# A change to a kernel

A Trainium2 kernel in raw Bass. Each change is traced through the code before it is run; then its result is given, and at the end why.

## The inputs

The reference program's inputs, by name, type and shape:

~~~text
L0_attn_x: float32 [2, 512, 256]
L0_attn_qkv_w: float32 [3072, 256]
L0_attn_qkv_b: float32 [3072]
L0_attn_out_w: float32 [256, 2048]
L0_attn_out_b: float32 [256]
L0_attn_sinks: float32 [32]
L0_ffn_ln1_w: float32 [256]
L0_ffn_wq: float32 [256, 2048]
L0_ffn_wk: float32 [256, 512]
L0_ffn_wv: float32 [256, 512]
L0_ffn_wo: float32 [2048, 256]
L0_ffn_ln2_w: float32 [256]
L0_ffn_gate_w: float32 [256, 8]
L0_ffn_w1: float32 [8, 256, 1024]
L0_ffn_w2: float32 [8, 1024, 256]
L0_ffn_w3: float32 [8, 256, 1024]
L0_c: float32 [2, 256]
L0_wmod: float32 [256, 1536]
~~~

## The kernel

This version passes the check below. Parts that the changes do not touch are left out, as marked.

~~~python
from contextlib import ExitStack
import concourse.bass as bass
from concourse import mybir
F32 = mybir.dt.float32
F32R = mybir.dt.float32r
U32 = mybir.dt.uint32
I32 = mybir.dt.int32
ALU = mybir.AluOpType
ACT = mybir.ActivationFunctionType
P = 128
BATCH, SEQ, D = 2, 512, 256
NT = BATCH * SEQ // P
TB = SEQ // P
KC = D // P
HD = 64
HALF = HD // 2
NKV, QM = 8, 4
HQ = QM * HD
QKV = HQ + 2 * HD
NE, FF = 8, 1024
NF = FF // P
EW = 2 * KC * FF + NF * D
EV = EW // 2
TP = 320
XT = -(-TP // P)
MAXP = 2 * NT * P // TP + NE
MAXT = ((MAXP + 1) * TP + XT * P + P - 1) // P - 2
NPC = 8
PC = EW // NPC
# ... lines 30 to 32 left out
NMOD = 6 * D
SEGU = NKV * TB
NU = 4 * SEGU
# ... lines 36 to 38 left out
def windowed(u):
    return u < 2 * SEGU
# ... lines 41 to 47 left out
def ahead(u):
    quad, m = divmod(u, QUAD)
    if u % SEGU in (15, 18):
        return ("f", 2 * (u // SEGU + 1) + (u % SEGU == 18), 0)
# ... lines 52 to 55 left out
    for first, part in ((0, 2), (3, 3), (9, 4), (12, 5)):
        if m in (first, first + 1):
            g = 4 * quad + part
            return ("q", g, m - first) if g < NG else None
# ... lines 60 to 91 left out
def turns(u):
    return 0 <= u < NU and ahead(u) is not None and ahead(u)[2] == 1 and ahead(u)[:2] in TURN
def build(nc, x, w_attn, wo_attn, b_attn, outb, sinks, w_ffn, wo_ffn, ln1, ln2, gate, w_moe,
          cT, wmod, rope_cos, rope_sin, mask_win, mask_causal, ident, expert_ids, before, xg, yg, out):
# ... lines 96 to 98 left out
    with ctx:
        def sb(name, shape, dt=F32):
            return ctx.enter_context(nc.sbuf_tensor(name, shape, dt))
# ... lines 102 to 104 left out
        def sem(name):
            return ctx.enter_context(nc.semaphore(name))
# ... lines 107 to 109 left out
        outb_b = sb("outb_b", [P, D])
        ln1_b = sb("ln1_b", [P, D])
        ln2_b = sb("ln2_b", [P, D])
        ids = sb("ids", [P, NE])
        modb = sb("modb", [P, BATCH, NMOD])
        xN = sb("xN", [P, NT, D])
        yN = sb("yN", [P, NT, D])
        hb = sb("hb", [P, TB, D])
        hTh = sb("hTh", [P, KC, NT * P], F32R)
        hTl = sb("hTl", [P, KC, NT * P], F32R)
        sq = sb("sq", [P, D])
# ... lines 121 to 149 left out
        woraw = sb_att("woraw", [P, 2 * D])
# ... lines 151 to 154 left out
        woh = sb_att("woh", [P, 2, 2 * D], F32R)
        wol = sb_att("wol", [P, 2, 2 * D], F32R)
# ... lines 157 to 181 left out
        hb2 = sb("hb2", [P, TB, D])
        second = sb("second", [P, NT, D])
# ... lines 184 to 191 left out
        topi = sb("topi", [P, NT, 8], U32)
        topf = sb("topf", [P, NT, 8])
        tops = sb("tops", [P, NT])
        topr = sb("topr", [P, NT])
        topw = sb("topw", [P, NT, 2])
        cc = sb("cc", [P, 2, NT, NE])
        picked = sb("picked", [P, NT, NE])
        before_s = sb("before_s", [P, P])
        runs = sb("runs", [P, 4, 4 + NT, NE])
        slotf = sb("slotf", [P, NT, NE])
        chosen = sb("chosen", [P, 2, NT, NE])
        slotr = sb("slotr", [P, 2 * NT])
        slots = sb("slots", [P, 2 * NT], U32)
        slots_out = sb("slots_out", [P, 2 * NT], U32)
        order = sb("order", [P, 2, NT])
        share = sb("share", [P, 2, NT])
        bound = sb("bound", [P, NT])
        above = sb("above", [P, NE, NT])
        ntil = sb("ntil", [P, NE])
        bases = sb("bases", [P, 4, 4 + NE])
        base_i = sb("base_i", [P, NE + 1], I32)
        wgt_hi = [sb(f"wgt_hi{i}", [P, EW], F32R) for i in range(2)]
        wgt_lo = [sb(f"wgt_lo{i}", [P, EW], F32R) for i in range(2)]
        fh, fl = (wgt_lo[1][:, i * NT * D:(i + 1) * NT * D].rearrange("p (t d) -> p t d", t=NT) for i in range(2))
        sel = wgt_hi[1][:, 0:NT * TP].rearrange("p (t n) -> p t n", t=NT)
        mrawV = sb("mrawV", [P, EV])
        mrawB = sb("mrawB", [P, EV])
        xin = sb("xin", [P, XT, D])
        iota = xin[:, :, :].rearrange("p j d -> p (j d)")[:, 0:TP]
        relu_s = sb("relu_s", [P, 2, TP])
        gated = sb("gated", [P, 2, TP])
        ysbT = sb("ysbT", [P, KC, TP])
        ysb = modb[:, 0, 0:XT * D].rearrange("p (j d) -> p j d", d=D)
        NR = 4
        xTh, xTl = (a[:, :, :].rearrange("p k n -> p (k n)")[:, 0:KC * TP].rearrange("p (k n) -> p k n", k=KC)
                    for a in (hTh, hTl))
        gTh, gTl = (a[:, :, :].rearrange("p k n -> p (k n)")[:, KC * TP:(KC + NR) * TP].rearrange("p (r n) -> p r n", r=NR)
                    for a in (hTh, hTl))
        def raw_piece(q):
            at = q % (NPC // 2) * PC
            return (mrawV if q < NPC // 2 else mrawB)[:, at:at + PC]
        def bank(name):
# ... lines 234 to 239 left out
        psU, psGt, psD, psTr = psS, psX, [psO, psP], psY
# ... lines 241 to 247 left out
        ld_k = sem("ld_k")
        ld_t = sem("ld_t")
        ld_i = sem("ld_i")
        ld_wq = sem("ld_wq")
        ld_wkv = sem("ld_wkv")
        ld_wo = sem("ld_wo")
        ld_q = sem("ld_q")
        ld_kt = sem("ld_kt")
        st_out = sem("st_out_of_stage")
        st_k = sem("st_k0")
        ld_e = [sem(f"ld_e{q}") for q in range(NPC)]
        ld_xg = sem("ld_xg")
        ld_g = [[sem(f"ld_g{i}_{t}") for t in range(NT)] for i in range(2)]
        ld_before = sem("ld_before")
        v_sel = sem("v_sel")
        a_fh = sem("a_fh")
        g_fl = sem("g_fl")
        g_iota = sem("g_iota")
# ... lines 266 to 271 stand in the diff
        v_mod = sem("v_mod")
        v_gate = sem("v_gate")
        v_stat = sem("v_stat")
        v_aggr = sem("v_aggr")
        v_var = sem("v_var")
        v_h = sem("v_h")
        v_htl = sem("v_htl")
        v_pj = sem("v_pj")
        v_k0 = sem("v_k0")
        v_max = sem("v_max")
        v_den = sem("v_den")
        v_rden = sem("v_rden")
        v_pl = sem("v_pl")
        v_os = sem("v_os")
        v_ye = sem("v_ye")
        v_u = sem("v_u")
        v_lmax = sem("v_lmax")
        v_pick = sem("v_pick")
        v_slot = sem("v_slot")
# ... lines 291 to 332 left out
        w_hi = sem("w_hi")
        w_lo = sem("w_lo")
        s_x = sem("s_x")
        a_x = sem("a_x")
        v_x = sem("v_x")
        m_up = sem("m_up")
        m_gate = sem("m_gate")
        m_relu = sem("m_relu")
        m_g = sem("m_g")
        m_gh = sem("m_gh")
        m_gl = sem("m_gl")
        m_dn = sem("m_dn")
        a_yd = sem("a_yd")
        v_yd = sem("v_yd")
        s_yt = sem("s_yt")
        a_yo = sem("a_yo")
        v_yo = sem("v_yo")
        block = ctx.enter_context(nc.Block())
        def wait(eng, signal, value):
            if value > 0:
                eng.wait_ge(signal, value)
        def apart(eng):
# ... lines 355 to 362 stand in the diff
                    one(e, i)
        @block.sync
        def _(sp):
            def load_wq(g):
                wait(sp, g_wq, g)
                w = (w_attn if g < NG // 2 else w_ffn)[g % NKV].rearrange("p (k c) -> p k c", k=KC)
                for k in range(KC):
                    for r in range(2):
                        dst = wqraw[:, k, r * P:(r + 1) * P]
                        if g < NG // 2:
                            src = w[:, k, 0:HQ].rearrange("p (h r d) -> p h r d", h=QM, r=2)[:, :, r, :]
                            dst = dst.rearrange("p (h d) -> p h d", h=QM)
                        else:
                            src = w[:, k, r * P:(r + 1) * P]
                        sp.dma_start(dst, src).then_inc(ld_wq, 16)
            def load_wkv(quad, which):
                wait(sp, g_wkv, 2 * quad + which)
                four = (w_attn if quad < NQUAD // 2 else w_ffn)[4 * (quad % 2):4 * (quad % 2) + 4]
                for k in range(KC):
                    at = k * QKV + HQ + which * HD
                    for r in range(2):
                        src = four[:, :, at + r * HALF:at + (r + 1) * HALF].rearrange("g p d -> p g d")
# ... lines 385 to 445 left out
            def load_expert(e, pieces):
                gone = 0 if e == 0 else NPC if e == 1 else NPC * first_pass_of(sp, e - 1) + NPC
                for q in pieces:
                    if e == 1:
                        sp.wait_ge(w_lo, q + 1)
                    elif e > 1:
                        sp.wait_ge(w_lo, gone - NPC + q + 1)
# ... lines 453 to 557 left out
                    load_wo(g + 3)
                if m == 12:
                    if more:
                        place(g + 4)
                    if quad + 2 < NQUAD:
                        load_wkv(quad + 2, 1)
                if m == 14 and more:
                    store_q(g + 5)
                    load_wq(g + 7)
                    load_wo(g + 4)
            for u in range(NU):
                if u < 2 * SEGU - QUAD // 2:
                    step_window(u)
                else:
                    step_causal(u)
            sp.wait_ge(s_Y, NU)
            sp.dma_start(before_s[:, :], before).then_inc(ld_before, 16)
            load_expert(0, range(NPC))
# ... lines 576 to 585 stand in the diff
            sp.wait_ge(st_res, 16 * NT)
        @block.gpsimd
        def _(pool):
            G = nc.gpsimd
            GA, GB = modb[:, :, 2 * D:3 * D], modb[:, :, 5 * D:6 * D]
            gsign = cB[:, :, :].rearrange("p n q -> p (n q)").rearrange("p (b d) -> p b d", b=BATCH)
            done = [0]
            def link(ins):
                done[0] += 1
                ins.then_inc(g_seq, 1)
                pool.wait_ge(g_seq, done[0])
            def gate_rows(m, piece):
                if piece == 0:
                    link(G.tensor_scalar(gsign, m, 0.0, 2.0, ALU.is_ge, ALU.mult))
                elif piece == 1:
                    link(G.tensor_scalar(gsign, gsign, 1.0, None, ALU.subtract))
                elif piece == 2:
                    link(G.tensor_tensor(m, m, gsign, ALU.mult))
# ... lines 604 to 607 left out
            def low_wq(g):
                pool.wait_ge(a_wqh, g + 1)
                apart(pool)
                G.tensor_tensor(wql[:, g % 2, :, :], wqraw[:, :, :], wqh[:, g % 2, :, :], ALU.subtract).then_inc(g_wq, 1)
            def low_wkv(quad, which):
                pool.wait_ge(a_wkvh, 2 * quad + which + 1)
                apart(pool)
                G.tensor_tensor(wkvl[:, which, :, :], wkvraw[:, :, :], wkvh[:, which, :, :], ALU.subtract).then_inc(g_wkv, 1)
            def low_wo(g):
                pool.wait_ge(a_woh, g + 1)
                apart(pool)
# ... lines 619 to 631 left out
            def rope_sum(pair):
                pool.wait_ge(v_pj, ITEM[pair + (1,)])
                apart(pool)
                G.tensor_tensor(tmp[:, 0, :], tmp[:, 0, :], tmp[:, 1, :], ALU.subtract).then_inc(r_sum, 1)
                G.tensor_tensor(tmp[:, 2, :], tmp[:, 2, :], tmp[:, 3, :], ALU.add).then_inc(r_sum, 1)
            def rope_low(pair):
                n = TURN[pair]
                for r in range(2):
                    pool.wait_ge(a_rh, 2 * n - 1 + r)
                    apart(pool)
                    G.tensor_tensor(st[:, 1, r, :], tmp[:, 2 * r, :], st[:, 0, r, :], ALU.subtract).then_inc(g_pl, 1)
            def out_low(u):
                pool.wait_ge(a_oh, u + 1)
                apart(pool)
                G.tensor_tensor(ol[:, u % 2, :], oS[:, u % 2, :], oh[:, u % 2, :], ALU.subtract).then_inc(g_ol, 1)
            def spread(u):
                pool.wait_ge(v_rden, u + 1)
                wait(pool, s_rx, u)
                apart(pool)
                G.tensor_copy(rdenx[:, :].rearrange("p (h d) -> p h d", h=QM),
                              rden[:, u % 4, :].unsqueeze(2).broadcast_to([P, QM, HD])).then_inc(g_rx, 1)
            def residual(t):
                pool.wait_ge(v_ye, t + 1)
                apart(pool)
                link(G.tensor_tensor(yN[:, t, :], yN[:, t, :], GA[:, t // TB, :], ALU.mult))
                G.tensor_tensor(xN[:, t, :], xN[:, t, :], yN[:, t, :], ALU.add).then_inc(g_x, 1)
            def step(u):
                seg, r = divmod(u, SEGU)
                if 0 <= u - 4 < NU:
                    out_low(u - 4)
                if seg in (1, 2) and 3 <= r < 3 + TB:
                    residual(TB * (seg - 1) + r - 3)
                if turns(u - 1):
                    rope_low(ahead(u - 1)[:2])
                if u < NU:
                    low_weights(u)
                if turns(u):
# ... lines 669 to 674 stand in the diff
            pads = vpad[:, :, :, :, 0:8 * HD].rearrange("p a c t (g x) -> p (a c t) g x", x=2 * HD)[:, :, :, 0:HD]
            G.memset(pads.bitcast(F32), 0.0)
            G.memset(vpad[:, :, :, :, 8 * HD:9 * HD].rearrange("p a c t x -> p (a c t) x").bitcast(F32), 0.0).then_inc(g_pad, 1)
            low_wq(0)
            low_wkv(0, 0)
            rope_low(("q", 0))
            low_wkv(0, 1)
            low_wq(1)
            low_wo(0)
            rope_sum(("q", 1))
            rope_low(("q", 1))
            low_wkv(1, 0)
            low_wq(2)
            for u in range(NU + 5):
                step(u)
            pool.wait_ge(s_Y, NU)
            link(G.tensor_copy(iota[:, 0:NE], ids[:, :]))
            n = NE
            while n < TP:
                m = min(2 * n, TP)
                last = G.tensor_scalar(iota[:, n:m], iota[:, 0:m - n], float(n), None, ALU.add)
                if m < TP:
                    link(last)
                else:
                    last.then_inc(g_iota, 1)
                n = m
            for t in range(NT):
                pool.wait_ge(a_fh, t + 1)
                apart(pool)
                G.tensor_tensor(fl[:, t, :], rows_of(t), fh[:, t, :], ALU.subtract).then_inc(g_fl, 1)
            for q in range(NPC - 2):
                pool.wait_ge(w_hi, q + 1)
                apart(pool)
# ... lines 708 to 722 stand in the diff
                    G.indirect_dma_start(rows_of(t) if i == 0 else second[:, t, :], None, yg[:, :],
                                         bass.IndirectOffsetOnAxis(ap=slots_out[:, n:n + 1], axis=0))\
                     .then_inc(ld_g[i][t], 16)
        @block.tensor
        def _(pe):
            mm = nc.tensor.matmul
            turn = nc.tensor.transpose
            def modulation(n):
                c, b = n // BATCH, n % BATCH
                if b == 0:
                    pe.wait_ge(ld_c, 32) if c == 0 else pe.wait_ge(ld_m, 16)
                wait(pe, v_mod, n - 1)
                for k in range(KC):
                    last = mm(psS[n % 2][:, :], cB[:, k * BATCH + b, :], wmod_s[:, k, c * 512:(c + 1) * 512],
                              start=(k == 0), stop=(k == KC - 1))
                last.then_inc(s_mod, 1)
            def turn_trig():
                pe.wait_ge(ld_i, 16)
# ... lines 741 to 855 left out
            def out_project(u):
                seg, t, g = u // SEGU, u % TB, u // TB
# ... lines 858 to 860 left out
                first = g % NKV == 0 and t % 2 == 0
                if first:
                    wait(pe, v_ye, TB * (seg - 1) + t + 2)
                n = 0
                for i in range(2):
                    for a, w in ((oh, woh), (ol, woh), (oh, wol)):
                        last = mm(psY[t // 2][:, t % 2 * D:(t % 2 + 1) * D], a[:, u % 2, i * P:(i + 1) * P],
                                  w[:, g % 2, i * D:(i + 1) * D], start=(first and n == 0),
# ... lines 869 to 891 left out
            def step_causal(u):
# ... lines 893 to 900 left out
                if u == 2 * SEGU:
# ... lines 902 to 944 left out
            for u in range(NU + 5):
                if u < 2 * SEGU:
# ... lines 947 to 980 left out
            def turn_tokens(i):
                pe.wait_ge(ld_xg, 16 * i)
                wait(pe, a_yo, i)
                wait(pe, v_yo, i)
                for k in range(KC):
                    for j in range(XT):
                        last = nc.tensor.transpose(psTr[k][:, j * P:(j + 1) * P], xin[:, j, k * P:(k + 1) * P], idn[:, :])
                last.then_inc(s_x, 1)
            def hidden(e, m, f, ps):
                hi, lo = wgt_hi[e % 2], wgt_lo[e % 2]
                n = 0
                for k in range(KC):
                    at = (m * KC + k) * FF + f * P
                    for w, a in ((hi, xTh), (hi, xTl), (lo, xTh)):
                        n += 1
                        last = mm(ps[f % 2][:, 0:TP], w[:, at:at + P], a[:, k, :], start=(n == 1), stop=(n == 3 * KC))
                return last
            def turn_output(i):
                pe.wait_ge(a_yd, i + 1)
                pe.wait_ge(v_yd, i + 1)
                for j in range(XT):
                    at = min(j * P, TP - P)
                    for m in range(KC):
                        last = nc.tensor.transpose(psTr[j // 2][:, (j % 2 * KC + m) * P:(j % 2 * KC + m + 1) * P],
                                                   ysbT[:, m, at:at + P], idn[:, :])
                last.then_inc(s_yt, 1)
            def down(e, i, f):
                pe.wait_ge(m_gl, NF * i + f + 1)
                hi, lo = wgt_hi[e % 2], wgt_lo[e % 2]
                for m in range(KC):
                    at = 2 * KC * FF + f * D + m * P
                    for n, (w, a) in enumerate(((hi, gTh), (hi, gTl), (lo, gTh))):
# ... lines 1013 to 1022 stand in the diff
                apart(pe)
            def one(e, i):
                pe.wait_ge(v_x, i + 1)
                for f in range(NF):
                    if f > 1:
                        pe.wait_ge(m_relu, NF * i + f - 1)
                    hidden(e, 0, f, psU).then_inc(m_up, 1)
                    if f > 1:
                        pe.wait_ge(m_g, NF * i + f - 1)
                    hidden(e, 1, f, psGt).then_inc(m_gate, 1)
                    if f == 0:
                        turn_output(i)
                    else:
# ... lines 1036 to 1041 stand in the diff
            pe.wait_ge(v_slot, 1)
            for m in range(KC):
                last = mm(psD[m][:, 0:TP], idn[:, :], hb[:, 0:2, :].rearrange("p t d -> p (t d)")[:, 0:TP],
                          start=True, stop=True)
            last.then_inc(m_dn, 1)
            for t in range(NT):
                pe.wait_ge(v_sel, t + 1)
                pe.wait_ge(g_fl, t + 1)
                for k in range(KC):
                    for n, a in enumerate((fh, fl)):
                        last = mm(psTr[k][:, 0:TP], a[:, t, k * P:(k + 1) * P], sel[:, t, :],
                                  start=(t == 0 and n == 0), stop=(t == NT - 1 and n == 1))
            last.then_inc(s_x, 1)
            experts(pe, begin, one)
            turn_output(first_pass_of(pe, NE))
        @block.scalar
        def _(act):
            copy = lambda o, i: nc.scalar.activation(o, i, ACT.Copy)
            def root(n, b):
                act.wait_ge(v_var, n + 1)
                at = slice(0, NT) if b is None else slice(b * TB, (b + 1) * TB)
                nc.scalar.activation(sd[:, at], vare[:, at], ACT.Sqrt).then_inc(a_root, 1)
            def high(item):
# ... lines 1065 to 1067 left out
                if kind == "f":
                    at = index % TB * 2 * P
                    copy(hTh[:, :, at:at + 2 * P], ps[:, :].rearrange("p (k n) -> p k n", k=KC)).then_inc(a_pj, 1)
                elif kind == "v":
# ... lines 1072 to 1076 left out
                    copy(dst, ps[:, 0:4 * HD].rearrange("p (g d) -> p g d", g=4)).then_inc(a_pj, 1)
                else:
                    if part == 0:
                        act.wait_ge(st_out, OUT[PAIR[kind, index] - 1])
                    copy(st[:, 0, part, :], ps[:, :]).then_inc(a_pj, 1)
# ... lines 1082 to 1088 left out
            def sink_exp(u):
                act.wait_ge(v_es, u + 1)
                wait(act, v_den, u - 3)
                nc.scalar.activation(esink[:, u % 4, :], esin[:, u % 4, :], ACT.Exp).then_inc(a_es, 1)
            def probs_hi(u, k):
                kt = KT[u] + k + 1
                act.wait_ge(s_X, kt)
                wait(act, s_PV, kt - 2)
                copy(pTh[:, kt % 2, :], psX[kt % 2][:, :]).then_inc(a_ph, 1)
            def scale_of(u):
                act.wait_ge(s_rx, u + 1)
                wait(act, v_os, u - 1)
                copy(rS[:, u % 2, :], psO[:, 2 * P:4 * P]).then_inc(a_rx, 1)
            def out_hi(u):
                act.wait_ge(v_os, u + 1)
                wait(act, s_Y, u - 1)
                copy(oh[:, u % 2, :], oS[:, u % 2, :]).then_inc(a_oh, 1)
            squared = [0]
# ... lines 1107 to 1113 stand in the diff
                squared[0] += 1
                nc.scalar.activation(sq[:, :], yN[:, t, :], ACT.Square, accum_out=ssq[:, t:t + 1]).then_inc(a_sq, 1)
            def clear(i):
# ... lines 1117 to 1128 stand in the diff
                    if r in (10, 11):
                        for i in range(2):
                            n = TB * (seg - 1) + 2 * (r - 10) + i
                            square(n, (v_u, n + 1))
                    if r == 12:
                        root(2 * seg, b)
                if seg == 3:
                    if r in (5, 6):
                        for i in range(2):
                            t = 2 * (r - 5) + i
                            square(t, (v_ye, 2 * TB + t + 1))
                    if r == 9:
                        root(5, b)
                if seg == 4 and r in (2, 4):
                    for i in range(2):
                        square(TB + r - 2 + i, (v_ye, 3 * TB + r - 1 + i))
            def high_wq(g):
                act.wait_ge(ld_wq, 64 * (g + 1))
                if g >= 2:
                    act.wait_ge(s_pj, ITEM["q", g - 2, 1])
                copy(wqh[:, g % 2, :, :], wqraw[:, :, :]).then_inc(a_wqh, 1)
            def high_wkv(quad, which):
# ... lines 1151 to 1153 left out
                copy(wkvh[:, which, :, :], wkvraw[:, :, :]).then_inc(a_wkvh, 1)
            def high_wo(g):
# ... lines 1156 to 1158 left out
                copy(woh[:, g % 2, :], woraw[:, :]).then_inc(a_woh, 1)
# ... lines 1160 to 1171 left out
            def rope_high(pair):
# ... lines 1173 to 1175 left out
                for r in range(2):
                    act.wait_ge(r_sum, 2 * n - 1 + r)
                    copy(st[:, 0, r, :], tmp[:, 2 * r, :]).then_inc(a_rh, 1)
# ... lines 1179 to 1201 left out
            def step_causal(u):
# ... lines 1203 to 1214 left out
                if u == 2 * SEGU:
# ... lines 1216 to 1246 left out
            for i, src in ((0, costok), (1, sintok)):
                copy(tmp[:, 2 + i, :].rearrange("p (t j d) -> p t j d", t=TB, j=4),
                     src[:, :, HALF:HD].unsqueeze(2).broadcast_to([P, TB, 4, HALF])).then_inc(a_trig, 1)
            root(0, None)
            high_wkv(0, 0)
            for i, dst in ((0, cosT), (1, sinT)):
                act.wait_ge(s_trig, i + 1)
                copy(dst[:, :], psY[i][:, :]).then_inc(a_trig, 1)
# ... lines 1255 to 1258 left out
            for r in range(2):
                act.wait_ge(v_k0, 1 + r)
                copy(st0[:, 0, r, :], tmp0[:, 2 * r, :]).then_inc(a_k0, 1)
            act.wait_ge(ld_k, 16 * (N_CONST + 16))
            act.wait_ge(v_seq, 1)
            copy(biasv[0:33, :], biasraw).then_inc(a_bias, 1)
# ... lines 1265 to 1271 left out
            high_wq(2)
            for u in range(NU + 5):
                if u < 2 * SEGU:
                    step_window(u)
                else:
                    step_causal(u)
            def features_hi(t):
                act.wait_ge(v_h, 4 * TB + t + 1)
                copy(fh[:, t, :], rows_of(t)).then_inc(a_fh, 1)
            root(6, 1)
            act.wait_ge(s_Y, NU)
            for t in range(TB):
                features_hi(t)
            for t in range(TB, NT):
                act.wait_ge(s_ht, t - TB + 1)
                copy(hTh[:, :, t * P:(t + 1) * P], psX[t % 2][:, 0:D].rearrange("p (k n) -> p k n", k=KC)).then_inc(a_hth, 1)
            for t in range(TB, NT):
                features_hi(t)
# ... lines 1290 to 1318 stand in the diff
                for f in range(NF):
                    act.wait_ge(m_up, NF * i + f + 1)
                    if f > 1:
                        act.wait_ge(m_g, NF * i + f - 1)
                    nc.scalar.activation(relu_s[:, f % 2, :], psU[f % 2][:, 0:TP], ACT.Relu).then_inc(m_relu, 1)
# ... lines 1324 to 1342 stand in the diff
        def _(dve):
            V = nc.vector
            reached = {}
            def link(ins, signal=v_seq):
                reached[signal.name] = reached.get(signal.name, 0) + 1
                ins.then_inc(signal, 1)
                dve.wait_ge(signal, reached[signal.name])
            def modulation_rows(n):
                c, b = n // BATCH, n % BATCH
                dve.wait_ge(s_mod, n + 1)
                V.tensor_copy(modb[:, b, c * 512:(c + 1) * 512], psS[n % 2][:, :]).then_inc(v_mod, 1)
            SA, CA, GA, SB, CB, GB = (modb[:, :, i * D:(i + 1) * D] for i in range(6))
            def modulate(dst, src, t, c, s):
                b = t // TB
                link(V.scalar_tensor_tensor(dst, src[:, t, :], mv[:, t, 0:1], c[:, b, :], ALU.subtract, ALU.mult))
                return V.scalar_tensor_tensor(dst, dst, rs[:, t:t + 1], s[:, b, :], ALU.mult, ALU.add)
            def finish_root(n, at):
                dve.wait_ge(a_root, n + 1)
                link(V.reciprocal(rs[:, at], sd[:, at]))
            def mean_square(n, at):
                dve.wait_ge(a_sq, n)
                link(V.tensor_scalar(vare[:, at], ssq[:, at], 1.0 / D, EPS, ALU.mult, ALU.add), v_var)
            def aggregate(tiles, at):
                done = reached.get(v_aggr.name, 0)
                for t in tiles:
                    V.bn_aggr(mv[:, t, :], stats[:, t, :]).then_inc(v_aggr, 1)
                reached[v_aggr.name] = done + len(tiles)
                dve.wait_ge(v_aggr, done + len(tiles))
                link(V.tensor_scalar(vare[:, at], mv[:, at, 1], EPS, None, ALU.add), v_var)
            def rope(pair, part):
# ... lines 1373 to 1382 left out
                apart(dve)
# ... lines 1384 to 1407 left out
            def mask_max(u, j):
# ... lines 1409 to 1413 left out
                apart(dve)
# ... lines 1415 to 1439 left out
            def take_y(n):
                seg, t = divmod(n, TB)
                dve.wait_ge(s_Y, SEGU * (seg + 1) - TB + t // 2 * 2 + 2)
                tile = seg % BATCH * TB + t
                src = psY[t // 2][:, t % 2 * D:(t % 2 + 1) * D]
                V.tensor_tensor(yN[:, tile, :], src, outb_b[:, :] if seg < 2 else yN[:, tile, :], ALU.add).then_inc(v_ye, 1)
            def between(u):
                seg, r = divmod(u, SEGU)
# ... lines 1448 to 1509 left out
            def step_causal(u):
# ... lines 1511 to 1521 left out
                if u == 2 * SEGU:
# ... lines 1523 to 1591 left out
            for u in range(NU + 5):
                if u == 2 * SEGU:
                    dve.wait_ge(v_max, QM * u)
                    link(V.memset(mcau[:, 2 * P:3 * P], 0.0))
                if u < 2 * SEGU:
# ... lines 1597 to 1605 left out
            link(V.memset(bases[:, :, :], 0.0))
            link(V.memset(bound[:, 0:1], -1.0))
            for k in range(1, NT):
                last = V.memset(bound[:, k:k + 1], float(k * TP))
            link(last)
            for t in range(TB, NT):
                dve.wait_ge(a_hth, t - TB + 1)
                V.tensor_tensor(hTl[:, :, t * P:(t + 1) * P], psX[t % 2][:, 0:D].rearrange("p (k n) -> p k n", k=KC),
# ... lines 1614 to 1624 left out
            for i in range(2):
                last = V.tensor_tensor(cc[:, i, :, :], ids[:, :].unsqueeze(1).broadcast_to([P, NT, NE]),
                                       topf[:, :, i:i + 1].broadcast_to([P, NT, NE]), ALU.is_equal)
# ... lines 1628 to 1634 left out
            link(V.tensor_tensor(slotf[:, :, :], psO[:, 0:NT * NE].rearrange("p (t e) -> p t e", e=NE),
                                 runs[:, 3, 3:3 + NT, :], ALU.add))
            link(V.tensor_tensor(above[:, :, :], runs[:, 3, 3 + NT, :].unsqueeze(2).broadcast_to([P, NE, NT]),
                                 bound[:, :].unsqueeze(1).broadcast_to([P, NE, NT]), ALU.is_gt))
            link(V.tensor_reduce(bases[:, 0, 4:4 + NE], above[:, :, :], mybir.AxisListType.X, ALU.add))
            for n in range(3):
                link(V.tensor_tensor(bases[:, n + 1, 4:4 + NE], bases[:, n, 4:4 + NE],
                                     bases[:, n, 4 - (1 << n):4 + NE - (1 << n)], ALU.add))
            link(V.tensor_copy(base_i[:, :], bases[:, 3, 3:4 + NE]))
            link(V.scalar_tensor_tensor(slotf[:, :, :], bases[:, 3, 3:3 + NE].unsqueeze(1).broadcast_to([P, NT, NE]), float(TP),
                                        slotf[:, :, :], ALU.mult, ALU.add))
            for i in range(2):
                link(V.tensor_tensor(chosen[:, i, :, :], slotf[:, :, :], cc[:, i, :, :], ALU.mult))
            link(V.tensor_reduce(slotr[:, :], chosen[:, :, :, :].rearrange("p i t e -> p (i t) e"), mybir.AxisListType.X, ALU.add))
            link(V.tensor_copy(slots[:, :], slotr[:, :]), v_slot)
            s0, s1 = slotr[:, 0:NT], slotr[:, NT:2 * NT]
            link(V.tensor_tensor(order[:, 0, :], s0, s1, ALU.min))
            dve.wait_ge(g_iota, 1)
            for t in range(NT):
                V.tensor_scalar(sel[:, t, :], iota[:, :], order[:, 0, t:t + 1], None, ALU.is_equal).then_inc(v_sel, 1)
            link(V.tensor_tensor(order[:, 1, :], s0, s1, ALU.max))
            link(V.tensor_scalar(slots_out[:, :], order[:, :, :].rearrange("p i t -> p (i t)"), float(TP), None, ALU.add),
                 v_slot)
            link(V.tensor_tensor(logit[:, :, :], logit[:, :, :], top[:, :, 0:1].broadcast_to([P, NT, NE]), ALU.subtract), v_lmax)
            dve.wait_ge(a_rt, 1)
            link(V.tensor_reduce(prs[:, :], pr[:, :, :], mybir.AxisListType.X, ALU.add))
            link(V.reciprocal(prr[:, :], prs[:, :]))
            link(V.tensor_tensor(pr[:, :, :], pr[:, :, :], prr[:, :].unsqueeze(2).broadcast_to([P, NT, NE]), ALU.mult))
            for t in range(NT):
                last = V.max(top[:, t, :], pr[:, t, :])
            link(last)
            link(V.tensor_tensor(tops[:, :], top[:, :, 0], top[:, :, 1], ALU.add))
            link(V.reciprocal(topr[:, :], tops[:, :]))
            link(V.tensor_tensor(topw[:, :, :], top[:, :, 0:2], topr[:, :].unsqueeze(2).broadcast_to([P, NT, 2]), ALU.mult))
            def shares():
                link(V.tensor_tensor(order[:, 0, :], s0, s1, ALU.is_lt))
                link(V.tensor_tensor(order[:, 1, :], s0, s1, ALU.is_gt))
                for i in range(2):
                    link(V.tensor_tensor(share[:, i, :], topw[:, :, 0], order[:, i, :], ALU.mult))
                    link(V.tensor_tensor(slotr[:, 0:NT], topw[:, :, 1], order[:, 1 - i, :], ALU.mult))
                    link(V.tensor_tensor(share[:, i, :], share[:, i, :], slotr[:, 0:NT], ALU.add))
            def split_lo(e, q, done):
                at = slice(q * PC, (q + 1) * PC)
# ... lines 1678 to 1695 stand in the diff
                for f in range(NF):
                    dve.wait_ge(m_gate, NF * i + f + 1)
                    dve.wait_ge(m_relu, NF * i + f + 1)
                    V.tensor_tensor(gated[:, f % 2, :], psGt[f % 2][:, 0:TP], relu_s[:, f % 2, :], ALU.mult).then_inc(m_g, 1)
# ... lines 1700 to 1709 stand in the diff
                split_lo(0, q, 0)
            shares()
# ... lines 1712 to 1718 stand in the diff
            for t in range(NT):
                b = t // TB
                dve.wait_ge(ld_g[1][t], 16)
                link(V.scalar_tensor_tensor(yN[:, t, :], second[:, t, :], share[:, 1, t:t + 1], yN[:, t, :], ALU.mult, ALU.add))
                link(V.tensor_tensor(yN[:, t, :], yN[:, t, :], GB[:, b, :], ALU.mult))
                V.tensor_tensor(xN[:, t, :], xN[:, t, :], yN[:, t, :], ALU.add).then_inc(v_out, 1)
def _tables():
    import math
    import numpy as np
    theta, scaling, alpha, beta, icl = 150000.0, 32.0, 1.0, 32.0, 128
    half = HD // 2
    freq = theta ** (np.arange(0, HD, 2, dtype=np.float32) / HD)
    concentration = 0.1 * math.log(scaling) + 1.0
    low = half * math.log(icl / (beta * 2 * math.pi)) / math.log(theta)
    high = half * math.log(icl / (alpha * 2 * math.pi)) / math.log(theta)
    ramp = np.clip((np.arange(half, dtype=np.float32) - low) / (high - low), 0.0, 1.0)
    keep = 1.0 - ramp
    inv_freq = 1.0 / (scaling * freq) * (1.0 - keep) + 1.0 / freq * keep
# ... lines 1737 to 1744 left out
    before = np.where(j <= i, NEG, 0.0)
# ... lines 1746 to 1750 left out
def kernel(L0_attn_x, L0_attn_qkv_w, L0_attn_qkv_b, L0_attn_out_w, L0_attn_out_b, L0_attn_sinks,
# ... lines 1752 to 1761 left out
    def out_by_round(wo):
        return arr(wo).reshape(NKV, 2, P, D).transpose(0, 2, 1, 3).reshape(NKV, P, 2 * D)
# ... lines 1764 to 1793 left out
    for name in ("xg", "yg"):
        args.append(nc.dram_tensor(name, ((MAXT + 2) * P, D), F32, kind="Internal").ap())
    args.append(nc.dram_tensor("out_x", (BATCH, SEQ, D), F32, kind="ExternalOutput").ap())
    build(nc, *args)
    r = run_bass_kernel_spmd(nc, [arrays], core_ids=[0])
    return r.results[0]["out_x"]
~~~

## The check

Each version is built for the chip and then run in the instruction-level simulator with its race detector on. The run must end, and the outputs must be finite and agree with the reference within bounds. A version can fail by a data race, a semaphore race, a deadlock, NaN or inf, wrong values, a read of memory that it has not written, or a refusal by the build. The simulator fills memory that was never written with NaN and refuses most reads of bytes that still belong to an earlier tile.

## Change 1, to the kernel above

~~~diff
--- before.py
+++ after.py
@@ -266,6 +266,7 @@
         st_zero = sem("st_zero")
         st_xg = sem("st_xg")
         st_y = sem("st_y")
+        st_z = sem("st_z")
         st_res = sem("st_res")
         v_seq = sem("v_seq")
         v_cb = sem("v_cb")
@@ -355,8 +356,8 @@
             eng.nop(nofuse=True)
         def first_pass_of(eng, e):
             return eng.value_load(base_i[0:1, bass.ds(e, 1)], min_val=0, max_val=MAXP)
-        def experts(eng, begin, one):
-            for e in range(NE):
+        def experts(eng, begin, one, of=range(NE)):
+            for e in of:
                 first, end = first_pass_of(eng, e), first_pass_of(eng, e + 1)
                 begin(e, first)
                 with eng.Fori(first, end) as i:
@@ -576,10 +577,6 @@
             sp.wait_ge(v_slot, 1)
             for e in range(1, NE):
                 load_expert(e, range(NPC))
-                if e == 1:
-                    sp.wait_ge(v_sel, NT)
-                    sp.wait_ge(st_xg, 16 * 2 * NT)
-                    sp.dma_start(xin[:, :, :], xg[TP:TP + XT * P, :].rearrange("(j p) d -> p j d", p=P)).then_inc(ld_xg, 16)
             for t in range(NT):
                 sp.wait_ge(v_out, t + 1)
                 sp.dma_start(out[t // TB, t % TB * P:(t % TB + 1) * P, :], xN[:, t, :]).then_inc(st_res, 16)
@@ -669,6 +666,11 @@
                     rope_sum(ahead(u)[:2])
                 if 0 <= u - 1 < NU:
                     spread(u - 1)
+                if u == SEGU - 1:
+                    rows = yg.rearrange("(t p) d -> p t d", p=P)
+                    first, end = (MAXT + 2) * 7 // 8, MAXT + 2
+                    pool.dma_start(rows[:, first:end, :], sq[:, :].unsqueeze(1).broadcast_to([P, end - first, D]))\
+                        .then_inc(st_y, 16)
                 if seg in (0, 2) and 20 <= r < 25:
                     gate_rows(GA if seg == 0 else GB, r - 20)
             G.memset(sq[:, :], 0.0).then_inc(g_zero, 1)
@@ -708,15 +710,39 @@
                 at = slice(q * PC, (q + 1) * PC)
                 G.tensor_tensor(wgt_lo[0][:, at], raw_piece(q), wgt_hi[0][:, at], ALU.subtract).then_inc(w_lo, 1)
             pool.wait_ge(v_slot, 1)
-            pool.wait_ge(st_zero, 16 * 15)
+            pool.wait_ge(st_zero, 16 * 14)
             for t in range(NT):
                 for i in range(2):
                     n = i * NT + t
                     G.indirect_dma_start(xg[:, :], bass.IndirectOffsetOnAxis(ap=slots[:, n:n + 1], axis=0),
                                          rows_of(t), None).then_inc(st_xg, 16)
+            def load_tokens(i):
+                pool.dma_start(xin[:, :, :], xg[bass.ds(i * TP, XT * P), :].rearrange("(j p) d -> p j d", p=P))\
+                    .then_inc(ld_xg, 16)
+            def results(e, i):
+                pool.wait_ge(a_yo, i + 1)
+                pool.wait_ge(v_yo, i + 1)
+                apart(pool)
+                pool.dma_start(yg[bass.ds(i * TP, 2 * P), :].rearrange("(j p) d -> p j d", p=P), ysb[:, 0:2, :])\
+                    .then_inc(st_y, 16)
+                pool.dma_start(yg[bass.ds(i * TP + 2 * P, TP - 2 * P), :], ysb[XT * P - TP:P, 2, :]).then_inc(st_y, 16)
+                tokens(e, i)
+            def tokens(e, i):
+                pool.wait_ge(s_x, i + 2)
+                apart(pool)
+                load_tokens(i + 2)
+            pool.wait_ge(v_sel, NT)
+            pool.wait_ge(st_xg, 16 * 2 * NT)
+            pool.dma_start(xin[:, :, :], xg[TP:TP + XT * P, :].rearrange("(j p) d -> p j d", p=P)).then_inc(ld_xg, 16)
+            experts(pool, lambda e, first: apart(pool), results, range(NE - 1))
             pool.wait_ge(v_slot, 2)
             for i in range(2):
-                pool.wait_ge(st_y, 32 * first_pass_of(pool, NE - 1 + i) + 48)
+                if i == 0:
+                    pool.wait_ge(st_y, 32 * first_pass_of(pool, NE - 1) + 16)
+                    pool.wait_ge(st_z, 48)
+                else:
+                    experts(pool, lambda e, first: apart(pool), tokens, range(NE - 1, NE))
+                    pool.wait_ge(st_z, 32 * (first_pass_of(pool, NE) - first_pass_of(pool, NE - 1)) + 48)
                 apart(pool)
                 for t in range(NT):
                     n = i * NT + t
@@ -1013,10 +1039,12 @@
                         last = mm(psD[m][:, 0:TP], w[:, at:at + P], a[:, f % NR, :],
                                   start=(f == 0 and n == 0), stop=(f == NF - 1 and n == 2))
                 return last
+            begun = [None]
             def begin(e, first):
+                begun[0] = first
                 if e:
-                    pe.wait_ge(w_hi, NPC * first + NPC)
-                    pe.wait_ge(w_lo, NPC * first + NPC)
+                    pe.wait_ge(w_hi, NPC * first + NPC - 1)
+                    pe.wait_ge(w_lo, NPC * first + NPC - 1)
                 else:
                     pe.wait_ge(w_hi, NPC - 2)
                     pe.wait_ge(w_lo, NPC - 2)
@@ -1036,6 +1064,9 @@
                         if e == 0 and f == 1:
                             pe.wait_ge(w_hi, NPC)
                             pe.wait_ge(w_lo, NPC)
+                        if e and f == 5:
+                            pe.wait_ge(w_hi, NPC * begun[0] + NPC)
+                            pe.wait_ge(w_lo, NPC * begun[0] + NPC)
                         down(e, i, f - 1)
                 turn_tokens(i + 1)
                 down(e, i, NF - 1).then_inc(m_dn, 1)
@@ -1107,7 +1138,8 @@
             def square(t, ready):
                 act.wait_ge(*ready)
                 if squared[0] == 0:
-                    act.wait_ge(st_zero, 16 * 15)
+                    act.wait_ge(st_zero, 16 * 14)
+                    act.wait_ge(st_z, 16)
                     act.wait_ge(st_y, 16)
                 else:
                     act.wait_ge(a_sq, squared[0])
@@ -1117,12 +1149,13 @@
                 rows = (xg if i < 8 else yg).rearrange("(t p) d -> p t d", p=P)
                 first, end = (MAXT + 2) * (i % 8) // 8, (MAXT + 2) * (i % 8 + 1) // 8
                 act.dma_start(rows[:, first:end, :], sq[:, :].unsqueeze(1).broadcast_to([P, end - first, D]))\
-                   .then_inc(st_zero if i < 15 else st_y, 16)
+                   .then_inc(st_zero if i < 14 else st_z, 16)
             def between(u):
                 seg, r = divmod(u, SEGU)
                 b = (seg - 1) % BATCH
                 if seg == 0 and r % 2 == 1:
-                    clear(r // 2)
+                    if r // 2 < 15:
+                        clear(r // 2)
                 if seg in (1, 2):
                     if r == 8:
                         root(2 * seg - 1, b)
@@ -1290,29 +1323,31 @@
             def split_hi(e, q):
                 act.wait_ge(ld_e[q], 16 * (e + 1))
                 copy(wgt_hi[e % 2][:, q * PC:(q + 1) * PC], raw_piece(q)).then_inc(w_hi, 1)
-            def load_tokens(i):
-                act.dma_start(xin[:, :, :], xg[bass.ds(i * TP, XT * P), :].rearrange("(j p) d -> p j d", p=P))\
-                   .then_inc(ld_xg, 16)
-            def tokens_hi(i, load=True):
+            def tokens_hi(i):
                 act.wait_ge(s_x, i + 1)
-                if load:
-                    load_tokens(i + 1)
                 for k in range(KC):
-                    last = copy(xTh[:, k, :], psTr[k][:, 0:TP])
-                last.then_inc(a_x, 1)
+                    copy(xTh[:, k, :], psTr[k][:, 0:TP]).then_inc(a_x, 1)
             def output(i):
                 act.wait_ge(m_dn, i + 1)
                 copy(ysbT[:, 0, :], psD[0][:, 0:TP]).then_inc(a_yd, 1)
-            def store(i):
+            def store(i, first=None):
                 act.wait_ge(s_yt, i + 1)
-                act.wait_ge(st_y, 32 * i + 16)
+                if first is None:
+                    act.wait_ge(st_y, 32 * i + 16)
+                else:
+                    act.wait_ge(st_y, 32 * first + 16)
+                    act.wait_ge(st_z, 32 * (i - first) + 16)
                 copy(ysb[:, 0:2, :], psTr[0][:, :].rearrange("p (j d) -> p j d", d=D)).then_inc(a_yo, 1)
+                if first is None:
+                    return
                 act.wait_ge(a_yo, i + 1)
                 act.dma_start(yg[bass.ds(i * TP, 2 * P), :].rearrange("(j p) d -> p j d", p=P), ysb[:, 0:2, :])\
-                   .then_inc(st_y, 16)
+                   .then_inc(st_z, 16)
                 act.wait_ge(v_yo, i + 1)
-                act.dma_start(yg[bass.ds(i * TP + 2 * P, TP - 2 * P), :], ysb[XT * P - TP:P, 2, :]).then_inc(st_y, 16)
+                act.dma_start(yg[bass.ds(i * TP + 2 * P, TP - 2 * P), :], ysb[XT * P - TP:P, 2, :]).then_inc(st_z, 16)
+            begun = [None]
             def begin(e, first):
+                begun[0] = first
                 apart(act)
             def one(e, i):
                 output(i)
@@ -1324,19 +1359,21 @@
                     act.wait_ge(m_g, NF * i + f + 1)
                     copy(gTh[:, f % NR, :], gated[:, f % 2, :]).then_inc(m_gh, 1)
                     if f == 0:
-                        store(i)
-                    if e + 1 < NE:
+                        store(i, begun[0] if e == NE - 1 else None)
+                    if e + 1 < NE and f < NF - 1:
                         split_hi(e + 1, f)
                 tokens_hi(i + 1)
+                if e + 1 < NE:
+                    split_hi(e + 1, NPC - 1)
             for q in range(NPC):
                 split_hi(0, q)
             act.wait_ge(v_lmax, 1)
             nc.scalar.activation(pr[:, :, :], logit[:, :, :], ACT.Exp).then_inc(a_rt, 1)
-            tokens_hi(0, load=False)
+            tokens_hi(0)
             experts(act, begin, one)
             tiles = first_pass_of(act, NE)
             output(tiles)
-            store(tiles)
+            store(tiles, first_pass_of(act, NE - 1))
             act.wait_ge(ld_xg, 16 * (tiles + 1))
             apart(act)
         @block.vector
@@ -1678,18 +1715,24 @@
                 dve.wait_ge(w_hi, done + q + 1)
                 V.tensor_tensor(wgt_lo[e % 2][:, at], raw_piece(q), wgt_hi[e % 2][:, at], ALU.subtract).then_inc(w_lo, 1)
             def tokens_lo(i):
-                dve.wait_ge(a_x, i + 1)
                 for k in range(KC):
+                    dve.wait_ge(a_x, KC * i + k + 1)
                     last = V.tensor_tensor(xTl[:, k, :], psTr[k][:, 0:TP], xTh[:, k, :], ALU.subtract)
                 last.then_inc(v_x, 1)
             def output(i):
                 dve.wait_ge(m_dn, i + 1)
                 V.tensor_copy(ysbT[:, 1, :], psD[1][:, 0:TP]).then_inc(v_yd, 1)
-            def store(i):
+            def store(i, first=None):
                 dve.wait_ge(s_yt, i + 1)
-                dve.wait_ge(st_y, 32 * i + 16)
+                if first is None:
+                    dve.wait_ge(st_y, 32 * i + 16)
+                else:
+                    dve.wait_ge(st_y, 32 * first + 16)
+                    dve.wait_ge(st_z, 32 * (i - first) + 16)
                 V.tensor_copy(ysb[:, 2, :], psTr[1][:, 0:D]).then_inc(v_yo, 1)
+            begun = [None]
             def begin(e, first):
+                begun[0] = first
                 apart(dve)
             def one(e, i):
                 output(i)
@@ -1700,10 +1743,12 @@
                     dve.wait_ge(m_gh, NF * i + f + 1)
                     V.tensor_tensor(gTl[:, f % NR, :], gated[:, f % 2, :], gTh[:, f % NR, :], ALU.subtract).then_inc(m_gl, 1)
                     if f == 0:
-                        store(i)
-                    if e + 1 < NE:
+                        store(i, begun[0] if e == NE - 1 else None)
+                    if e + 1 < NE and f < NF - 1:
                         split_lo(e + 1, f, NPC * i + NPC)
                 tokens_lo(i + 1)
+                if e + 1 < NE:
+                    split_lo(e + 1, NPC - 1, NPC * i + NPC)
             tokens_lo(0)
             dve.wait_ge(w_lo, NPC - 2)
             for q in range(NPC - 2, NPC):
@@ -1712,7 +1757,7 @@
             experts(dve, begin, one)
             tiles = first_pass_of(dve, NE)
             output(tiles)
-            store(tiles)
+            store(tiles, first_pass_of(dve, NE - 1))
             for t in range(NT):
                 dve.wait_ge(ld_g[0][t], 16)
                 link(V.scalar_tensor_tensor(yN[:, t, :], rows_of(t), share[:, 0, t:t + 1], yN[:, t, :], ALU.mult, ALU.add))
~~~

### Trace

1. The hunks in order.
- New semaphore `st_z`.
- `experts` gains `of=range(NE)`.
- SP loses the first `xin` load.
- Pool issues the sixteenth clear (`sq` to `yg`) at `u == SEGU - 1`, on `st_y`.
- Pool's `st_zero` wait falls from 15 to 14 units of 16. Pool takes the first `xin` load, every later token load, and the `yg` stores of experts 0 to 6. The gather waits now use `st_y` and `st_z`.
- PE `begin` waits for one piece less of `w_hi` and `w_lo`; the rest is waited for at `f == 5`.
- ACT `square` and `clear` have new counts.
- ACT `tokens_hi` increments `a_x` per k. `store` stores only for expert 7, on `st_z`. Split piece 7 moves behind `tokens_hi`.
- DVE mirrors this: `a_x` counts, `store` waits, piece 7 behind `tokens_lo`.

2. Clears. MAXP = 2048//320 + 8 = 14, and MAXT = (4800 + 384 + 127)//128 - 2 = 39, so `xg` and `yg` have 41 row groups. SEGU = 32, so odd `r` gives `r // 2` = 0..15. ACT now does 0..14: 0..13 on `st_zero` (16·14 = 224) and 14 on `st_z` (16), rows 30..34. Pool writes 41·7//8 = 35 to 41, which is old clear 15, on `st_y` (16). Coverage is complete and disjoint. Every printed `st_zero` wait asks 16·14.

3. Does Pool's clear read `sq` safely? The writer is `G.memset(sq[:, :], 0.0).then_inc(g_zero, 1)`, on Pool, before the step loop. The Trainium skill says consecutive Pool instructions are no barrier between Q7 cores, so program order alone would not do. The printed lines do not show where `g_zero` is awaited; ACT's own clears need it from u = 1. Pool at u = 31 has run `out_low(27)`, which waits `a_oh` ≥ 28, an ACT increment issued after those clears. So an ACT wait before the first clear orders Pool too. The later write, `Square` into `sq`, comes after `act.wait_ge(st_z, 16)` and `act.wait_ge(st_y, 16)`. That first square is at u = 42, while Pool's clear at u = 31 needs only earlier ACT work, so no cycle arises.

4. First `xin` load on Pool. `iota` aliases `xin`. `pool.wait_ge(v_sel, NT)` means all eight `sel` reads are finished, and `st_xg` ≥ 256 means all sixteen scatters landed. DVE's `sel` needs `g_iota`, which Pool gave earlier. This closes.

5. Token count. The first load makes `ld_xg` 16. Pass i runs `tokens(e, i)`: wait `s_x` ≥ i+2, load index i+2. `s_x` is 1 after the selection matmuls and i+2 after `turn_tokens(i + 1)` in pass i, so `xin` has been read by then. `turn_tokens(i + 1)` wants `ld_xg` ≥ 16(i+1): pass 0 wants 16 (first load), pass 1 wants 32 (load of pass 0). The total is 16(tiles+1), the final ACT wait. The largest index ends at 15·320 + 384 = 5184, below 5248 rows. Only one load is in flight at a time.

6. Stores for experts 0 to 6. At pass i, `store(i)` on ACT and DVE waits `st_y` ≥ 32i+16. Pool's `results` waits `a_yo` and `v_yo` ≥ i+1, then issues two DMAs. At i = 0: 16 from the clear, then 48. At i = 1 both engines wait 48. So `ysb` is never overwritten while being read, and no two passes' increments mix. The second DMA reads `ysb[64:128, 2, :]`, 64 rows for 64 rows. Does Pool's `results(i)` block what it waits on? `a_yo` i+1 comes from f = 0 of pass i, which needs PE's `turn_output(i)`; that needs the previous `m_dn` and a token load Pool has already issued. No cycle.

7. Expert 7, with F = its first pass. `store(F)` waits `st_y` ≥ 32F+16 (clear plus F stores) and `st_z` ≥ 16. ACT then issues two DMAs, so `st_z` = 48. `store(F+1)` waits `st_z` ≥ 48. The final store has i = tiles and waits 32(tiles-F)+16. Pool's last wait, 32(tiles-F)+48, equals 16 plus 32 for each of tiles-F+1 stores. With no pass in expert 7, the final store alone gives 48, so the first gather wait is still met.

8. Can Pool's gather between the expert loops deadlock? After expert 6 Pool waits `st_z` ≥ 48, which needs ACT's f = 0 in pass F. Pass F can run: its tokens were turned at the end of pass F-1. Its closing `turn_tokens(F + 1)` needs 16(F+1), and the last expert 6 pass, i = F-1, already loaded index F+1. Only pass F+1 needs Pool's next load, which comes after the gathers. It closes.

9. Is the first gather's data complete? It takes `order[:, 0]`, the smaller slot of two distinct experts, hence expert 6 at most. Stores lag by one pass and `slots_out` adds TP, so the last wanted store is `store(F)`. Stores 0..F-1 are under 32F+16 on `st_y`, and F is under `st_z` 48. ACT's later stores write other rows, those of expert 7.

10. `a_x` by k. ACT increments twice per call; DVE waits KC·i+k+1: 1, 2 at i = 0, then 3, 4. DVE may now read `psTr[0]` while ACT reads `psTr[1]`. The two are different entries of `psY`, and a row of 2·256 fp32 fills one 2 KiB bank, so they are separate banks. The Trainium skill calls a collision only for the same bank and quadrant. DVE reads `psTr[1]` only after ACT's second copy. PE's next write there, `turn_output`, follows `v_x`.

11. Weights. EW = 6144, PC = 768. Piece 7 is columns 5376..6143. `down` f starts at 4096 + 256f, so f = 5 starts exactly at 5376 and pieces 0..6 suffice through `down` 4. PE waits for the full count at `f == 5`, before `down(4)`; `down(5)` follows at f = 6. No early read.

12. Counts and cycles for piece 7. After pass i of expert e, `w_hi` is 8 + 8(i+1). At F_e, piece 7 is the increment to 8F_e+8, which is the `f == 5` wait; `begin` asks 8F_e+7. Pieces keep ascending order, so DVE's `done + q + 1` with done = 8i+8 holds. ACT issues `split_hi(e + 1, 7)` after `tokens_hi(i + 1)` and before the next pass, and DVE the same after `tokens_lo`. Neither needs PE's f = 5. In later passes of the same expert the wait is already met.

13. Does late piece 7 hit a stale raw piece? SP reloads raw piece q for expert e after `w_lo` ≥ 8·first(e-1)+q+1; for q = 7 this is the last split of e-1, still the last in count. The written `wgt` half was last read by expert e-1, which `output(i)` waiting `m_dn` covers.

14. Legality. Pool's new DMAs touch SBUF and DRAM only, with no cast or transpose. `base_i` is complete before `v_slot` 1, which Pool waits for before its `value_load`. In the printed lines, `ld_xg` and `st_y` are now fed by Pool alone, `st_zero` and `st_z` by ACT alone.

15. Weighing. No count, alias or order fails in the printed lines. The unseen part is where `g_zero` is awaited. The riskiest new access is PE reading weights before piece 7 is split; the wait under `if e and f == 5` closes it ahead of `down(5)`. The change should pass the check.

Verdict before the run: it passes the check (chance of passing: 84 in 100).

### Result

The version was refused by the build.

~~~text
negative_wait: it waits on a semaphore against a negative constant, or a register that may be negative, for which a chip waits for ever: leave such a wait out: ['Activation_tmp_17295', 'Activation_tmp_17402', 'DVE_tmp_22520', 'DVE_tmp_22617', 'Pool_tmp_3186']
loaded_wait: it waits on a semaphore against a value that is loaded from memory and that nothing bounds; a chip waits for ever on a negative one: load it with value_load(min_val=, max_val=), which asserts them, or wait against max(value, 0): ['Activation_tmp_17295', 'Activation_tmp_17402', 'DVE_tmp_22520', 'DVE_tmp_22617', 'Pool_tmp_3186']
~~~

## Trying a fix

The message lists five waits whose value may be negative: two on Activation, two on DVE, one on Pool. They match the new `st_z` waits: `32 * (i - first) + 16` in `store`, built once in the loop of expert 7 and once at the end on each of ACT and DVE, and Pool's `32 * (first_pass_of(pool, NE) - first_pass_of(pool, NE - 1)) + 48`. Each loaded operand has bounds 0 to MAXP = 14, but nothing relates them, so a difference can reach -14 for the build. Step 7 checked only the true values. A repair must supply relative counts with a lower bound of their own: a loop from 0 and a loaded pass count. Sharing `st_y` would mix the Pool and ACT queues on one semaphore. At most 4 tiles of 320 hold 1024 tokens.

~~~diff
--- before.py
+++ after.py
@@ -25,5 +25,6 @@
 XT = -(-TP // P)
 MAXP = 2 * NT * P // TP + NE
-MAXT = ((MAXP + 1) * TP + XT * P + P - 1) // P - 2
+LASTP = -(-NT * P // TP)
+MAXT = ((MAXP + 1 + LASTP) * TP + XT * P + P - 1) // P - 2
 NPC = 8
 PC = EW // NPC
@@ -210,5 +211,5 @@
         ntil = sb("ntil", [P, NE])
         bases = sb("bases", [P, 4, 4 + NE])
-        base_i = sb("base_i", [P, NE + 1], I32)
+        base_i = sb("base_i", [P, NE + 2], I32)
         wgt_hi = [sb(f"wgt_hi{i}", [P, EW], F32R) for i in range(2)]
         wgt_lo = [sb(f"wgt_lo{i}", [P, EW], F32R) for i in range(2)]
@@ -357,4 +358,12 @@
         def first_pass_of(eng, e):
             return eng.value_load(base_i[0:1, bass.ds(e, 1)], min_val=0, max_val=MAXP)
+        def last_passes(eng):
+            return eng.value_load(base_i[0:1, bass.ds(NE + 1, 1)], min_val=0, max_val=LASTP)
+        def last_expert(eng, begin, one):
+            first, count = first_pass_of(eng, NE - 1), last_passes(eng)
+            begin(NE - 1, first)
+            with eng.Fori(0, count) as j:
+                one(NE - 1, first + j, j)
+            return first, count
         def experts(eng, begin, one, of=range(NE)):
             for e in of:
@@ -743,5 +752,5 @@
                 else:
                     experts(pool, lambda e, first: apart(pool), tokens, range(NE - 1, NE))
-                    pool.wait_ge(st_z, 32 * (first_pass_of(pool, NE) - first_pass_of(pool, NE - 1)) + 48)
+                    pool.wait_ge(st_z, 32 * last_passes(pool) + 48)
                 apart(pool)
                 for t in range(NT):
@@ -1331,5 +1340,5 @@
                 act.wait_ge(m_dn, i + 1)
                 copy(ysbT[:, 0, :], psD[0][:, 0:TP]).then_inc(a_yd, 1)
-            def store(i, first=None):
+            def store(i, first=None, j=None):
                 act.wait_ge(s_yt, i + 1)
                 if first is None:
@@ -1337,5 +1346,5 @@
                 else:
                     act.wait_ge(st_y, 32 * first + 16)
-                    act.wait_ge(st_z, 32 * (i - first) + 16)
+                    act.wait_ge(st_z, 32 * j + 16)
                 copy(ysb[:, 0:2, :], psTr[0][:, :].rearrange("p (j d) -> p j d", d=D)).then_inc(a_yo, 1)
                 if first is None:
@@ -1350,5 +1359,5 @@
                 begun[0] = first
                 apart(act)
-            def one(e, i):
+            def one(e, i, j=None):
                 output(i)
                 for f in range(NF):
@@ -1360,5 +1369,5 @@
                     copy(gTh[:, f % NR, :], gated[:, f % 2, :]).then_inc(m_gh, 1)
                     if f == 0:
-                        store(i, begun[0] if e == NE - 1 else None)
+                        store(i, begun[0] if e == NE - 1 else None, j)
                     if e + 1 < NE and f < NF - 1:
                         split_hi(e + 1, f)
@@ -1371,8 +1380,9 @@
             nc.scalar.activation(pr[:, :, :], logit[:, :, :], ACT.Exp).then_inc(a_rt, 1)
             tokens_hi(0)
-            experts(act, begin, one)
+            experts(act, begin, one, range(NE - 1))
+            first, count = last_expert(act, begin, one)
             tiles = first_pass_of(act, NE)
             output(tiles)
-            store(tiles, first_pass_of(act, NE - 1))
+            store(tiles, first, count)
             act.wait_ge(ld_xg, 16 * (tiles + 1))
             apart(act)
@@ -1678,5 +1688,6 @@
                 link(V.tensor_tensor(bases[:, n + 1, 4:4 + NE], bases[:, n, 4:4 + NE],
                                      bases[:, n, 4 - (1 << n):4 + NE - (1 << n)], ALU.add))
-            link(V.tensor_copy(base_i[:, :], bases[:, 3, 3:4 + NE]))
+            link(V.tensor_copy(base_i[:, 0:NE + 1], bases[:, 3, 3:4 + NE]))
+            link(V.tensor_copy(base_i[:, NE + 1:NE + 2], bases[:, 0, 3 + NE:4 + NE]))
             link(V.scalar_tensor_tensor(slotf[:, :, :], bases[:, 3, 3:3 + NE].unsqueeze(1).broadcast_to([P, NT, NE]), float(TP),
                                         slotf[:, :, :], ALU.mult, ALU.add))
@@ -1723,5 +1734,5 @@
                 dve.wait_ge(m_dn, i + 1)
                 V.tensor_copy(ysbT[:, 1, :], psD[1][:, 0:TP]).then_inc(v_yd, 1)
-            def store(i, first=None):
+            def store(i, first=None, j=None):
                 dve.wait_ge(s_yt, i + 1)
                 if first is None:
@@ -1729,5 +1740,5 @@
                 else:
                     dve.wait_ge(st_y, 32 * first + 16)
-                    dve.wait_ge(st_z, 32 * (i - first) + 16)
+                    dve.wait_ge(st_z, 32 * j + 16)
                 V.tensor_copy(ysb[:, 2, :], psTr[1][:, 0:D]).then_inc(v_yo, 1)
             begun = [None]
@@ -1735,5 +1746,5 @@
                 begun[0] = first
                 apart(dve)
-            def one(e, i):
+            def one(e, i, j=None):
                 output(i)
                 for f in range(NF):
@@ -1744,5 +1755,5 @@
                     V.tensor_tensor(gTl[:, f % NR, :], gated[:, f % 2, :], gTh[:, f % NR, :], ALU.subtract).then_inc(m_gl, 1)
                     if f == 0:
-                        store(i, begun[0] if e == NE - 1 else None)
+                        store(i, begun[0] if e == NE - 1 else None, j)
                     if e + 1 < NE and f < NF - 1:
                         split_lo(e + 1, f, NPC * i + NPC)
@@ -1755,8 +1766,9 @@
                 split_lo(0, q, 0)
             shares()
-            experts(dve, begin, one)
+            experts(dve, begin, one, range(NE - 1))
+            first, count = last_expert(dve, begin, one)
             tiles = first_pass_of(dve, NE)
             output(tiles)
-            store(tiles, first_pass_of(dve, NE - 1))
+            store(tiles, first, count)
             for t in range(NT):
                 dve.wait_ge(ld_g[0][t], 16)
~~~

The loop index `j` starts at 0 and the loaded count is at least 0, so none of the five waits can be negative. The count is bases row 0 of expert 7, copied before `v_slot`. As `first + j` may reach 17 by its bounds, MAXT grows to 49 and the clears cover the 51 row groups. The risks are the two-register expressions in waits and addresses, and faults that the refusal hid, such as the order of Pool's clear after `g_zero`. Chance of passing: 62 in 100.

The patched version passed the check.

The run confirms that the refusal is gone and that no second fault shows in the check; the patched version was not run on a chip. The patch answers the refusal: every wait keeps the value it had, now with a lower bound that the build can see. It therefore quiets the check and changes nothing in what the engines wait for. It is not true that a repair must supply relative counts: the message also offers a wait against `max(value, 0)`, which was not tried. The stores and token loads that the change moved stay where it put them. It grows `xg` and `yg` from 41 to 51 row groups, all cleared.

## Why change 1 failed

The rule is that a semaphore wait needs a value whose declared range cannot fall below zero; it is set by the build, which does not see that the prefix sums in `bases` never decrease. Before the change Pool's wait was `32 * first_pass_of(pool, NE - 1 + i) + 48`, and the waits in `store` on ACT and DVE were `32 * i + 16`: neither form has a subtraction. Real values were at least 16, so the repair mends no ordering.

On a chip. The build refuses this version, so no program exists and nothing reaches a chip.

The trace in hindsight. Step 7 is where it missed the fault. Its counts are right, but it puts true values into the waits and takes `i` not below `first` for granted; it never asks what range the build can give a difference of registers that are bounded separately. Step 14 checks legality by engine, memory, cast, transpose and who feeds each semaphore, but not by the range of a wait's value. Step 15 then concludes that the change should pass the check, which is false. The printed clue was `min_val=0, max_val=MAXP` on each load.

Step 7 also allows for "no pass in expert 7". That case does not exist: `bound[:, 0:1]` is -1.0, so `is_gt` against a count that is not negative always holds at least once. The patched version's lower bound of 0 is therefore safe, though not the tightest. The row groups of step 2 hold for change 1; the patched version has 51.

To carry over. When a change computes a semaphore wait's value from loaded registers or loop indices, above all by a subtraction, work out its lowest value from the declared bounds alone, not from what the data guarantee. If that is below zero, this build refuses it.
